# A change to a kernel

A Trainium2 kernel in raw Bass. Each change is traced through the code before it is run; then its result is given, and at the end why.

## The inputs

The reference program's inputs, by name, type and shape:

~~~text
L0_attn_x: float32 [4, 1024, 512]
L0_attn_wq: float32 [512, 512]
L0_attn_wk: float32 [512, 512]
L0_attn_wv: float32 [512, 512]
L0_attn_wo: float32 [512, 512]
L0_attn_bo: float32 [512]
L0_ffn_W1: float32 [2048, 512]
L0_ffn_b1: float32 [2048]
L0_ffn_W2: float32 [512, 2048]
L0_ffn_b2: float32 [512]
L1_attn_Wq: float32 [512, 512]
L1_attn_bq: float32 [512]
L1_attn_Wk: float32 [512, 512]
L1_attn_bk: float32 [512]
L1_attn_Wv: float32 [512, 512]
L1_attn_bv: float32 [512]
L1_attn_Wo: float32 [512, 512]
L1_attn_bo: float32 [512]
L1_ffn_W0: float32 [2048, 512]
L1_ffn_bias0: float32 [2048]
L1_ffn_W1: float32 [512, 2048]
L1_ffn_bias1: float32 [512]
~~~

## The kernel

This version passes the check below. Parts that the changes do not touch are left out, as marked.

~~~python
from contextlib import ExitStack
from dataclasses import dataclass
from dataclasses import dataclass
import numpy as np
import concourse.bass as bass
from concourse import mybir
F32 = mybir.dt.float32
F32R = mybir.dt.float32r
F16 = mybir.dt.float16
BF16 = mybir.dt.bfloat16
ALU = mybir.AluOpType
ACT = mybir.ActivationFunctionType
AX = mybir.AxisListType
P = 128
BATCH, SEQ, D, HID = 4, 1024, 512, 2048
HEADS = 16
HD = D // HEADS
KT = D // P
HT = HID // P
CH = 512
NCH = BATCH * SEQ // CH
CT = CH // P
GROUPS = D // P
HPG = P // HD
# ... lines 25 to 33 left out
class Phase(ExitStack):
# ... lines 35 to 37 left out
    def semaphore(self, name, start=0, by=None):
        handle = self.nc.alloc_semaphore(name=name)
        self.semaphores.append(handle)
        if start:
            (by or self.nc.gpsimd).sem_inc(handle, start)
        return handle
# ... lines 44 to 47 left out
def f32(ap):
    return ap.bitcast(F32)
# ... lines 50 to 54 left out
    def load(sp, first=0, last=len(jobs)):
        for n, (src, _, _) in list(enumerate(jobs))[first:last]:
# ... lines 57 to 60 left out
        for n, (_, hi, _) in enumerate(jobs):
            act.wait_ge(loaded[n % slots], 16 * (n // slots + 1))
            act.activation(hi, stage[:, n % slots, :], ACT.Copy).then_inc(hi_done, 1)
    def split_lo(dve, first=0, last=len(jobs)):
        for n, (_, hi, lo) in list(enumerate(jobs))[first:last]:
# ... lines 66 to 76 left out
def build_constants(nc, ctx):
    ident = ctx.enter_context(nc.sbuf_tensor("ident", [P, P], F32))
# ... lines 79 to 89 left out
class Scores:
# ... lines 91 to 112 left out
    def reduce_rows(self, dve, bank, junk, c, tile, g):
# ... lines 114 to 117 left out
        return dve.tensor_tensor_reduce(view(junk[:, 0:n]), bank, view(self.causal[:, SEQ - n:SEQ]), 1.0, FLOOR,
# ... lines 119 to 121 left out
    def negate_lo(self, dve, c):
        return dve.scalar_tensor_tensor(out=self.negmax[:, c, 1, :], in0=self.rowmax[:, c, :], scalar=-1.0,
# ... lines 124 to 130 stand in the diff
    PIECES, LENGTH = 12, 690
    STEP = (KT * HID - LENGTH) // (PIECES - 1)
    assert STEP * (PIECES - 1) + LENGTH == KT * HID and LENGTH >= STEP
    with Phase(nc) as ctx:
        sb = lambda n, s, d: ctx.enter_context(nc.sbuf_tensor(n, s, d))
        sem = ctx.semaphore
        w_hi = sb("p1_w_hi", [P, 3, KT, D], F32R)
        w_lo = sb("p1_w_lo", [P, 3, KT, D], F32R)
        xs = sb("p1_x", [P, KT, CH], F32)
        xT_hi = sb("p1_xT_hi", [P, 2, KT, CH], F32R)
        xT_lo = sb("p1_xT_lo", [P, 2, KT, CH], F32R)
# ... lines 142 to 149 left out
        jobs = [job for n, w in enumerate((wq, wk, wv)) for job in halves(w, w_hi[:, n, :, :], w_lo[:, n, :, :])]
        load_w, split_hi, split_lo, w_done, n_w = split_loader(nc, ctx, "p1_w", stage, jobs)
        const_done = sem("p1_const_done")
# ... lines 153 to 155 left out
        xt_lo = sem("p1_xt_lo")
        proj = sem("p1_proj")
# ... lines 158 to 163 stand in the diff
        w_max_turned, bound_step = sem("p1_w_max_turned"), sem("p1_bound_step")
        first_qk = [sem(f"p1_first_qk{u}") for u in range(2)]
# ... lines 166 to 168 left out
        x_v = x_t.rearrange("b (k p) (c t) -> b c p k t", p=P, c=2)
        raw_v = [w.rearrange("r n -> (r n)") for w in ffn_w]
        ENTRIES = [(0, t, g) for t in range(CT) for g in range(HPG)] + [(1, t, g) for t in range(CT) for g in range(HPG)]
# ... lines 172 to 184 left out
        with nc.Block() as block:
# ... lines 186 to 217 left out
            def _(sp):
# ... lines 219 to 222 left out
                def stores(b, u, last=False):
                    i = 0
                    for c in range(2):
# ... lines 226 to 233 left out
                        for t in range(CT):
# ... lines 235 to 237 left out
                            sp.dma_start(dst_v, v_out[:, t, :].rearrange("p (g e) -> p g e", g=GROUPS)).then_inc(v_stored[t], 16)
# ... lines 239 to 244 left out
                def all_stored(b):
                    for k in range(4):
                        sp.wait_ge(qk_stored[k], 1 + 64 * (b + 1))
                    for t in range(CT):
                        sp.wait_ge(v_stored[t], 1 + 32 * (b + 1))
                stores(0, None)
                all_stored(0)
                stores(1, 0)
                first.load_v(sp, v_dram, 0, 0, first_v)
                stores(2, 1)
# ... lines 255 to 260 stand in the diff
                sp.wait_ge(max_loaded, 16 * 2)
            @block.tensor
            def _(pe):
                pe.sem_inc(proj, 2 * OUTS)
                def scores(k):
                    c, tile, g = ENTRIES[k]
                    if k == 0:
                        pe.wait_ge(bound_step, 1)
                        for n in range(2):
                            mm = pe.transpose(psum[:, 0, n * P:(n + 1) * P], w_max_cols[:, n, :], ident[:, :])
                        mm.then_inc(w_max_turned, 1)
                        pe.wait_ge(first_qk[0], 16 * QK_LOADS)
                        pe.wait_ge(const_done, CONSTS)
# ... lines 274 to 281 left out
                    for k0 in range(0, n, keys):
                        bank = psum[:, k % 2 if c == 0 else k0 // keys, 0:keys]
                        mm = pe.matmul(bank, first.qst[0][0:3 * HD, c, g, tile * P:(tile + 1) * P],
                                       first.kst[0][0:3 * HD, g, k0:k0 + keys], start=True, stop=True)
                    mm.then_inc(s_ready, 1)
                def body(b, last):
                    for c in range(2):
                        pe.wait_ge(xt_lo, 8 * b + 4 * c + 4)
                        for o in range(OUTS):
# ... lines 291 to 299 left out
                            for kt in range(KT):
                                for part in range(3):
                                    xp = (xT_hi, xT_lo, xT_hi)[part]
# ... lines 303 to 309 left out
                                    mm = pe.matmul(bank, lhsT, rhs, start=(n == 0), stop=(n == 3 * KT - 1))
# ... lines 311 to 411 left out
class Projection:
    wo: object
    bo: object
    w_hi: object
    w_lo: object
    bias: object
# ... lines 418 to 423 stand in the diff
    x1: object
    xT_hi: object = None
    xT_lo: object = None
    def tile(self, pe, bank, o_hi, o_lo, t):
        tok = slice(t * P, (t + 1) * P)
# ... lines 429 to 435 stand in the diff
    KD = 3 * HD
    STEPS = [([(0, 0)], "seseeseeeeseevo"), ([(0, 1), (0, 3)], "sesessevo"),
# ... lines 438 to 441 left out
    N_STEPS = len(STEPS)
    HALF_ENDS = [3, N_STEPS]
    ST_PER_UNIT = HPG * N_STEPS
    first_query = lambda c, j: max(0, P * j - CH * c)
    def blocks_of(n):
        out = []
        for at, (c, j) in enumerate(STEPS[n][0]):
# ... lines 449 to 455 left out
    with Phase(nc) as ctx:
        sb = lambda n, s, d: ctx.enter_context(nc.sbuf_tensor(n, s, d))
        sem = ctx.semaphore
        kst, qst, vs, max_rows, bound = first.kst, first.qst, first.vs, first.max_rows, first.bound
        probs = sb("p2_probs", [P, 2, HPG, CH], F32)
        ones = sb("p2_ones", [P, HD], F32)
# ... lines 462 to 470 left out
        TERN_STEPS = 7
# ... lines 472 to 477 left out
        const_done = sem("p2_const_done")
# ... lines 479 to 486 left out
        st_ready = sem("p2_st_ready")
# ... lines 488 to 496 left out
        o_stored = after.o_stored
        w_stage = tmp[0:2]
        o_stage = [vs[0][:, :, :].rearrange("p t e -> p (t e)"), tmp[2]]
        bias_stage = first.causal[:, 0:D]
        FIRST_TERN_DONE = TERN_STEPS * (NU - 2) + TERN_STEPS
        w_loaded, oo_loaded = sem("p2_w_loaded"), sem("p2_oo_loaded")
# ... lines 503 to 508 stand in the diff
        BEHIND = 5
        ROUND = SHORT[:BEHIND] + [(0, 1, None, None)] + SHORT[BEHIND:] + LONG[:BEHIND] + [(1, 0, None, None)] + LONG[BEHIND:]
# ... lines 511 to 551 left out
        ENTRY_AT = [sum(entries_in(order) for _, order in STEPS[:n]) for n in range(N_STEPS + 1)]
        assert ENTRY_AT[N_STEPS] == PER_ROUND
        PARTS = 4
        AFTER = [HALF_ENDS[c] % N_STEPS for c in range(2)]
        FROM = [ENTRY_AT[n] + entries_in(STEPS[n][1].split("o")[0]) for n in AFTER]
# ... lines 557 to 565 left out
        with nc.Block() as block:
            @block.gpsimd
            def _(pool):
# ... lines 569 to 576 left out
                def ternarize(i, n, last):
                    w, out = raw[n], eighth(tern[:, n, :].rearrange("p (k n) -> p k n", k=n_rows[n]), n, i)
                    before = TERN_STEPS * (2 * i + n)
# ... lines 580 to 583 left out
                    pool.wait_ge(tern_step, before + 2)
                    pool.sem_inc(passed, 1)
                    pool.tensor_tensor(out, tiles(above[n], n), tiles(below[n], n), ALU.subtract).then_inc(tern_step, 1)
                    pool.wait_ge(tern_step, before + 3)
                    pool.sem_inc(passed, 1)
                    pool.tensor_tensor(tiles(below[n], n), tiles(w, n), f32(out), ALU.mult).then_inc(tern_step, 1)
                    pool.wait_ge(tern_step, before + 4)
# ... lines 591 to 593 left out
                def fold_kept(i, n, fold):
                    half = TW >> fold + 1
                    dst = below[n][:, 0:half] if half > KEPT else kept[:, n, bass.ds(i, 1), :].rearrange("p o k -> p (o k)")
# ... lines 597 to 604 stand in the diff
                    for s in range(2):
                        for n in range(N_STEPS):
                            if last and s == 1 and n == 0:
                                pool.wait_ge(s_used, S_RING + PER_ROUND * (NU - 1))
# ... lines 609 to 611 left out
                            for g in range(HPG):
                                for at, (c, j, q0, col) in enumerate(diagonal(n)):
                                    blk = probs[:, n % 2, g, col:col + P]
                                    if at == 0:
                                        pool.wait_ge(p_ready, 2 + 2 * ST_PER_UNIT * i + ST_PER_UNIT * s + HPG * n + g + 1)
                                        pool.sem_inc(passed, 1)
                                    pool.affine_select(out=blk, in_=blk, compare_op=ALU.is_ge, fill=0.0, base=0,
# ... lines 619 to 623 left out
            def _(sp):
# ... lines 625 to 633 left out
                def store(u, c):
                    sp.wait_ge(o_normed, 1 + 2 * u + c + 1)
                    sp.dma_start(o_dram[u, :, c * CH:(c + 1) * CH], o_out[:, c, :]).then_inc(o_stored[c], 16)
                def load_projection():
# ... lines 638 to 641 left out
                    sp.wait_ge(v_done, N_STEPS * (NU - 1))
                    for k in range(2):
                        src = o_dram[2 * k:2 * k + 2, :, 0:CH].rearrange("g p t -> p g t")
                        sp.dma_start(o_stage[k].rearrange("p (g t) -> p g t", t=CH), src).then_inc(oo_loaded, 16)
# ... lines 646 to 653 stand in the diff
                        u = 2 * i + s
                        end = last and s == 1
# ... lines 656 to 660 left out
                        if not last:
                            for c in range(2):
                                sp.wait_ge(p_ready, 2 + ST_PER_UNIT * u + HPG * (N_STEPS if c else HALF_ENDS[0] + CT))
# ... lines 664 to 666 left out
                        else:
                            sp.wait_ge(lo_done, 2)
                            sp.dma_start(after.o_in, o_dram[0:GROUPS, :, CH:2 * CH].rearrange("g p t -> p g t")).then_inc(next_loaded, 16)
# ... lines 670 to 676 left out
            def _(pe):
                def before(u, s, kind, n):
# ... lines 679 to 691 left out
                def score_entry(banks, e, u, s):
# ... lines 693 to 702 left out
                    for half, (bank, free, value) in enumerate(banks):
# ... lines 704 to 706 left out
                        mm = pe.matmul(psum[:, bank, 0:keys], qst[slot][0:KD, c, g, tile * P:(tile + 1) * P],
                                       kst[slot][0:KD, g, k0:k0 + keys], start=True, stop=True)
                    mm.then_inc(s_ready, 1)
                def scores_T(u, s, n, g):
# ... lines 711 to 716 left out
                    for c, j, q0, col in blocks_of(n):
                        mm = pe.matmul(psum[:, bank, col:col + CH - q0], kst[s][0:KD + 2, g, j * P:(j + 1) * P],
                                       qst[s][0:KD + 2, c, g, q0:CH], start=True, stop=True)
                    mm.then_inc(st_ready, 1)
                def with_v(u, s, n):
# ... lines 722 to 726 left out
                    pe.wait_ge(p_ready, 2 + ST_PER_UNIT * u + HPG * (n + 1))
                    if diagonal(n):
                        pe.wait_ge(p_masked, 2 * PER_UNIT * u + masks_to(n))
                    for c, j, q0, col in blocks_of(n):
                        for g in range(HPG):
                            mm = pe.matmul(O_BANK[g * HD:(g + 1) * HD, q0:CH], vs[s][:, j, g * HD:(g + 1) * HD],
                                           probs[:, n % 2, g, col:col + CH - q0], start=(n == half_at), stop=(n + 1 in HALF_ENDS))
# ... lines 734 to 741 stand in the diff
                        for g in range(HPG):
                            mm = pe.matmul(SUM_BANK[g * HD:(g + 1) * HD, q0:CH], ones[:, :],
                                           probs[:, n % 2, g, col:col + CH - q0], start=(n == half_at), stop=(n + 1 in HALF_ENDS))
                    mm.then_inc(ones_done, 1)
                def entry(u, s, k, end):
                    if not end:
# ... lines 748 to 750 left out
                        score_entry(before(u, s, "e", k), e, u, s)
                    elif k == turned(1):
                        score_entry(before(u, s, "e", k), LAST_ROUND, u, s)
                def step_in_order(u, s, n, end, behind=None):
                    head, k = 0, ENTRY_AT[n]
                    for what in STEPS[n][1]:
# ... lines 757 to 762 left out
                        elif behind and what == "v":
                            with_v(*behind)
# ... lines 765 to 770 stand in the diff
                    for n, step in enumerate(steps[:2 * N_STEPS]):
                        if n + 1 < len(steps):
# ... lines 773 to 778 left out
                pe.wait_ge(const_done, 2)
                pe.wait_ge(lo_done, 5)
                pe.wait_ge(p_ready, 2 + ST_PER_UNIT * NU)
                pe.wait_ge(s_used, S_RING + PER_ROUND * (NU - 1) + 1)
# ... lines 783 to 785 left out
            def _(act):
                act.sem_inc(p_ready, 2)
                act.sem_inc(o_read, 1)
                def evacuate(u, c):
                    act.wait_ge(v_done, N_STEPS * u + HALF_ENDS[c])
                    act.wait_ge(o_normed, 1 + 2 * u + c)
                    act.activation(o_raw[:, :], O_BANK, ACT.Copy).then_inc(o_read, 1)
                def exponentials(u, s, n):
                    col = first_column(n)
                    act.wait_ge(ones_done, N_STEPS * u + n + 1)
                    for g in range(HPG):
                        st = HPG * n + g
# ... lines 798 to 805 stand in the diff
                    for n, (u, s, step) in enumerate(steps[:2 * N_STEPS]):
                        if n + 1 < len(steps):
                            exponentials(*steps[n + 1])
# ... lines 809 to 814 stand in the diff
                    ahead, c, tile, g = e
                    unit = u + ahead
                    dve.wait_ge(s_ready, at + 1)
                    if tile is None:
                        dve.wait_ge(max_loaded[c], 1 + MAX_LOADS * unit)
                        dve.tensor_copy(max_rows[:, c, :], psum[0:2 * PER_UNIT, banks[0], 0:P]).then_inc(s_used, 1)
# ... lines 821 to 885 left out
                def body(i, last):
                    for s in range(2):
# ... lines 888 to 895 left out
                        entries(u, s, TO[1], FROM[0])
                        normalize_between(u, 0, u, s, FROM[0])
# ... lines 898 to 901 left out
                                normalize(u, 1, part)
                        else:
# ... lines 904 to 909 stand in the diff
        self.psum, self.first, self.size, self.turns = psum, first, size, per_iter // size
        self.filled = [ctx.semaphore(f"{name}_filled{k}", 1 + len(range(k, before, size)), nc.vector) for k in range(size)]
        self.freed = [ctx.semaphore(f"{name}_freed{k}", 1, nc.tensor) for k in range(size)]
    def bank(self, m):
        return self.psum[:, self.first + m % self.size, :]
    def wait_free(self, pe, it, m):
        self.wait_freed(pe, m % self.size, it * self.turns + m // self.size)
    def wait_full(self, eng, it, m):
        self.wait_filled(eng, m % self.size, it * self.turns + m // self.size + 1)
    def wait_filled(self, eng, bank, n):
        eng.wait_ge(self.filled[bank], 1 + n)
    def wait_freed(self, eng, bank, n):
        eng.wait_ge(self.freed[bank], 1 + n)
    def fill(self, ins, m):
        return ins.then_inc(self.filled[m % self.size], 1)
    def free(self, ins, m):
        return ins.then_inc(self.freed[m % self.size], 1)
def partials(pe, bank, terms):
    for n, (lhsT, rhs) in enumerate(terms):
        mm = pe.matmul(bank, lhsT, rhs, start=(n == 0), stop=(n == len(terms) - 1))
    return mm
class LayerNorm:
    FROM = 2 * CT
    def __init__(self, nc, ctx, name):
        sem = lambda k: ctx.semaphore(f"{name}_{k}")
# ... lines 935 to 939 left out
        self.summed, self.got_stats, self.got_mean = sem("summed"), sem("got_stats"), sem("got_mean")
# ... lines 941 to 954 left out
    def find_statistics(self, dve, n, src):
        for t in range(CT):
            self.statistics_of(dve, n, t, src)
        self.aggregate(dve, n)
    def statistics_of(self, dve, n, t, src):
        dve.wait_ge(self.summed, self.FROM + n * CT + t + 1)
        dve.bn_stats(self.stats[:, t, :], src(t)).then_inc(self.got_stats, 1)
    def aggregate(self, dve, n):
        dve.wait_ge(self.got_stats, n * CT + CT)
        dve.sem_inc(self.passed, 1)
        for t in range(CT):
            dve.bn_aggr(self.meanvar[:, t, :], self.stats[:, t, :]).then_inc(self.got_mean, 1)
    def normalize_tiles(self, dve, n, src, dst):
        dve.wait_ge(self.got_rstd, n + 1)
        for t in range(CT):
            dve.tensor_scalar(dst(t), src(t), self.meanvar[:, t, 0:1], self.rstd[:, t:t + 1],
                              ALU.subtract, ALU.mult).then_inc(self.normed, 1)
def rows(vec):
    return vec.rearrange("(o n) -> o n", o=1).to_broadcast([P, vec.shape[0]])
def phase_out0(nc, psum, ident, x, o_dram, x1_dram, tern, kept, alpha, got, ffn0_b1, b1c):
    NT = tern.shape[2]
    PIECES = 4
# ... lines 977 to 984 stand in the diff
        squares = sb("p3_squares", [P, NT // PIECES], F16)
        counts = sb("p3_counts", [P, 2, PIECES], F32)
        totals = sb("p3_totals", [P, 4], F32)
        per_count = sb("p3_per_count", [P, 4], F32)
        ln = LayerNorm(nc, ctx, "p3_ln")
        banks = Banks(nc, ctx, "p3_bank", psum, 0, 8, 2 * CT, before=CT)
# ... lines 991 to 997 stand in the diff
        turned, xt_hi, xt_lo = sem("p3_turned"), sem("p3_xt_hi"), sem("p3_xt_lo")
        stored = got.x1_stored
        x_v = x.rearrange("b (c t p) d -> b c p t d", c=2, p=P)
        def load_o(eng, b, c):
            src = o_dram[bass.ds(4 * b, GROUPS), :, c * CH:(c + 1) * CH].rearrange("g p t -> p g t")
            eng.dma_start(o_in[c], src).then_inc(o_loaded[c], 16)
        def later_batches(eng, body):
            with eng.Fori(0, BATCH - 2) as b:
                body(b, False)
            body(BATCH - 2, True)
        with nc.Block() as block:
            @block.sync
            def _(sp):
# ... lines 1011 to 1013 left out
                def body(b, last):
                    for c in range(2):
                        if not last:
                            sp.wait_ge(ln.summed, ln.FROM + 8 * b + 4 * c + 4)
                            sp.dma_start(xs[:, c, :, :], x_v[b + 1, c]).then_inc(x_loaded[c], 16)
                        elif c == 0:
                            sp.wait_ge(o_lo_done, 2 * BATCH)
                            sp.wait_ge(stored[0], 1 + 16 * b)
                            sp.dma_start(got.x1, x1_dram[0].rearrange("(t p) d -> p t d", p=P)).then_inc(next_loaded, 16)
                        sp.wait_ge(ln.normed, 8 * b + 4 * c + 4)
                        sp.dma_start(x1_dram[2 * b + c].rearrange("(t p) d -> p t d", p=P), x1[:, c, :, :]).then_inc(stored[c], 16)
                batches(sp, body)
                sp.wait_ge(b1_loaded, 16)
            @block.gpsimd
            def _(pool):
                ln.setup(pool)
                def body(b, last):
                    for c in range(2):
                        ln.pool_part(pool, 2 * b + c)
                batches(pool, body)
            @block.scalar
            def _(act):
                def count(n, q):
                    part = f32(tern[:, n, q * NT // PIECES:(q + 1) * NT // PIECES])
# ... lines 1038 to 1050 stand in the diff
                        banks.wait_filled(act, CT * c + CT - 1, b + 1)
                        act.activation(o_hi[c], o_in[c], ACT.Copy).then_inc(o_hi_done, 1)
                        if not last:
                            act.wait_ge(o_lo_done, 2 * b + c + 3)
                            load_o(act, b + 2, c)
# ... lines 1056 to 1058 left out
                later_batches(act, body)
                for k in range(KT):
                    act.wait_ge(turned, k + 1)
# ... lines 1062 to 1078 stand in the diff
                        for t in range(CT):
                            m = CT * c + t
                            pe.wait_ge(ln.summed, ln.FROM + 8 * b + m + 1)
                            banks.fill(got.tile(pe, banks.bank(m), o_hi[c], o_lo[c], t), m)
                later_batches(pe, body)
                pe.wait_ge(next_loaded, 16)
                for k in range(KT):
                    pe.wait_ge(ln.summed, ln.FROM + 8 * (BATCH - 1) + k + 1)
                    for t in range(CT):
                        mm = pe.transpose(psum[:, k, t * P:(t + 1) * P], got.x1[:, t, k * P:(k + 1) * P], ident[:, :])
                    mm.then_inc(turned, 1)
# ... lines 1090 to 1115 stand in the diff
                            next_x()
                        ln.normalize_tiles(dve, 2 * b + c, tile, tile)
                def next_x():
                    dve.wait_ge(counted, 2 * PIECES)
                    dve.tensor_reduce(totals[:, 2:4], counts[:, :, :], AX.X, ALU.add).then_inc(reduced, 1)
                    for k in range(KT):
                        dve.wait_ge(xt_hi, k + 1)
                        dve.tensor_tensor(got.xT_lo[:, k, :], psum[:, k, :], f32(got.xT_hi[:, k, :]), ALU.subtract).then_inc(xt_lo, 1)
# ... lines 1124 to 1129 left out
                dve.tensor_tensor(alpha[:, :], psum[:, 0, 0:2], per_count[:, 2:4], ALU.mult).then_inc(alpha_step, 1)
def phase_ffn0(nc, psum, ident, tern, kept, alpha, b1c, b2, got, x1_dram, y_dram, y_stored, after):
# ... lines 1132 to 1138 stand in the diff
        xT_lo = [got.xT_lo, sb("p4_xT_lo", [P, KT, CH], F32R)[:, :, :]]
        BL = 32
        pieces, turned = got.x1.rearrange("p t d -> p (t d)"), after.x1
# ... lines 1142 to 1144 left out
        ys = after.ys[:, 1, :].rearrange("p (t d) -> p t d", t=CT)
        max_cols = sb("p4_max_cols", [P, P], F32)
# ... lines 1147 to 1153 stand in the diff
        bias_loaded, x_loaded, cleared = sem("p4_bias_loaded"), sem("p4_x_loaded"), sem("p4_cleared")
        x_turned = sem("p4_x_turned")
        xt_hi, xt_lo = sem("p4_xt_hi", KT, nc.vector), sem("p4_xt_lo", 2 + KT, nc.tensor)
# ... lines 1157 to 1163 left out
        with nc.Block() as block:
            @block.sync
            def _(sp):
                sp.dma_start(b2r[:, :], rows(b2)).then_inc(bias_loaded, 16)
                for c in range(2):
                    sp.wait_ge(got.x1_stored[c], 1 + 16 * BATCH)
# ... lines 1170 to 1206 left out
            def _(act):
# ... lines 1208 to 1211 left out
                def body(b, last):
                    for c in range(2):
                        for t in range(HT):
# ... lines 1215 to 1223 left out
                            H.wait_freed(act, m % 2, HT * b + m // 2 + 1)
                            act.activation(h_hi[:, t % 2, :], h[:, t % 2, :], ACT.Copy).then_inc(hh_done, 1)
                            if HT // 2 < t <= HT // 2 + KT and not (c and last):
                                x_hi(b + c, 1 - c, t - HT // 2 - 1)
                            if t == HT // 4 and not last:
                                act.wait_ge(w_loaded[c], 16 * b + 16)
                                act.activation(w_half(after.w_hi, b, c), w_stage[:, c, :], ACT.Copy).then_inc(w_hi_done, 1)
                batches(act, body)
            @block.tensor
            def _(pe):
                def hidden(b, c, t):
                    if t == 0:
# ... lines 1236 to 1244 stand in the diff
                        for a in range(CT):
                            m = CT * c + a
                            if t == 0:
                                Y.wait_free(pe, b, m)
                            tok = slice(a * P, (a + 1) * P)
                            for part, src in enumerate((h_hi, h_lo)):
                                mm = pe.matmul(Y.bank(m), src[:, t % 2, tok], tern2[:, t, :], start=(t == 0 and part == 0),
                                               stop=(t == HT - 1 and part == 1))
                            if t == HT - 1:
                                Y.fill(mm, m)
                        if t < HT - 1:
                            mm.then_inc(h_used, 1)
# ... lines 1257 to 1342 left out
    def hidden(self, pe, bank, c, t):
        return partials(pe, bank, [(w[k][:, t * P:(t + 1) * P], self.xT[:, c, k, :]) for k in range(KT) for w in (self.w0_hi, self.w0_lo)])
def phase_linear_attention(nc, psum, ident, got, y_dram, y_stored, x1_dram, wo, bq, bk, bv, bo, decay_row, decay_col, residual, x3_dram, after):
    TT = SEQ // P
    EXT = P + HPG
    with Phase(nc) as ctx:
        sb = lambda n, s, d: ctx.enter_context(nc.sbuf_tensor(n, s, d))
        sem = ctx.semaphore
# ... lines 1351 to 1354 left out
        w_hi = [got.w_hi[:, n, :, :] for n in range(3)] + [wo_hi]
        w_lo = [got.w_lo[:, n, :, :] for n in range(3)] + [wo_lo]
        ys, x1, quant = got.ys, got.x1, got.quant
# ... lines 1358 to 1369 left out
        bias = sb("p5_bias", [P, 3, D], F32)
# ... lines 1371 to 1376 left out
        A = Banks(nc, ctx, "p5_abank", psum, 0, 4, 4 + 2 * TT + 4 * KT)
# ... lines 1378 to 1393 left out
        x2_biased, next_loaded = sem("p5_x2_biased"), sem("p5_next_loaded")
# ... lines 1395 to 1405 left out
        tok = lambda t: slice(t * P, (t + 1) * P)
        by_tile = lambda ap: ap.rearrange("p (t d) -> p t d", t=CT)
        tiles = lambda ap: ap.rearrange("(t p) d -> p t d", p=P)
        chunk = lambda ap, c: ap[:, CT * c:CT * c + CT, :]
# ... lines 1410 to 1413 left out
        with nc.Block() as block:
# ... lines 1415 to 1646 left out
            def _(dve):
# ... lines 1648 to 1678 left out
                def body(b, last):
# ... lines 1680 to 1721 left out
                    for t in range(TT):
# ... lines 1723 to 1731 left out
                        for half in range(2):
                            for g in range(2):
# ... lines 1734 to 1736 left out
                                ins = dve.tensor_tensor(heads(o_tok[:, t, at:at + P]), heads(halves[half][:, g, 0:P]),
# ... lines 1738 to 1762 left out
def phase_ffn1(nc, psum, b1, got, x3_dram, out):
    with Phase(nc) as ctx:
        sb = lambda n, s, d: ctx.enter_context(nc.sbuf_tensor(n, s, d))
        sem = ctx.semaphore
# ... lines 1767 to 1781 left out
        ln = LayerNorm(nc, ctx, "p6_ln")
        H = Banks(nc, ctx, "p6_hbank", psum, 0, 2, 2 * HT, before=1)
        h_done, h_used = sem("p6_h_done", 2, nc.tensor), sem("p6_h_used", 1)
        Y = Banks(nc, ctx, "p6_ybank", psum, 4, CT, 2 * CT)
# ... lines 1786 to 1793 left out
        stored = sem("p6_stored", 1, nc.vector)
        with nc.Block() as block:
# ... lines 1796 to 1863 left out
            def _(pe):
                def hidden(b, c, t):
                    if t == 0:
                        pe.wait_ge(x_ready, KT * (2 * b + c))
                    m = HT * c + t
                    H.wait_free(pe, b, m)
                    H.fill(got.hidden(pe, H.bank(m), c, t), m)
                def body(b, last):
                    def to_y(c, t):
# ... lines 1873 to 1875 left out
                        for a in range(CT):
# ... lines 1877 to 1879 left out
                            for part, w in enumerate((w1_hi, w1_lo)):
                                mm = pe.matmul(Y.bank(m), h[:, t % 2, a * P:(a + 1) * P], w(t), start=(t == 0 and part == 0),
# ... lines 1882 to 1939 left out
def same_place(nc, stack, one, other, side="left"):
    with ExitStack() as alone:
        first = alone.enter_context(nc.sbuf_tensor(*one, side=side))
    return first, stack.enter_context(nc.sbuf_tensor(*other, side=side))
def build_program(nc, x, x_t, l0_wq, l0_wk, l0_wv, l0_wo, l0_bo, f0_w1, f0_b1, f0_w2, f0_b2,
# ... lines 1945 to 1947 left out
    q_dram = nc.dram_tensor("q_parts", [groups, 2, P, SEQ], F32)
    k_dram = nc.dram_tensor("k_parts", [groups, 2, P, SEQ], F32)
    v_dram = nc.dram_tensor("v_rows", [groups, SEQ, P], F32)
    o_dram = nc.dram_tensor("attention_out", [groups, P, SEQ], F32)
    x1_dram = nc.dram_tensor("x1", [NCH, CH, D], F32)
# ... lines 1953 to 1955 left out
    with Phase(nc) as ctx:
        psum = ctx.enter_context(nc.psum_tensor("psum", [P, 8, CH], F32))
        y_stored = ctx.semaphore("y_stored", 1, nc.sync)
        handed = ctx.enter_context(ExitStack())
        ident = build_constants(nc, ctx)
        few = lambda n, s: ctx.enter_context(nc.sbuf_tensor(n, s, F32, side="right"))
        alpha, b1c, b0c = few("alpha", [P, 2]), few("ffn0_b1", [P, HT]), few("ffn1_b0", [P, HT])
        ident16 = ctx.enter_context(nc.sbuf_tensor("ident16", [P, P], F16, side="right"))
        few("level", [P, (nc.sbuf_top - nc.sbuf_base) % LINE // 4])
        with ExitStack() as layer0:
            sb = lambda n, s, d: layer0.enter_context(nc.sbuf_tensor(n, s, d))
            ffn_w = (f0_w1, f0_w2)
# ... lines 1968 to 1992 stand in the diff
            longer.close()
            far = lambda n, s, d: handed.enter_context(nc.sbuf_tensor(n, s, d, side="right"))
            w_hi = far("la_w_hi", [P, 3, KT, D], F32R)
            raw_lo, w_lo = same_place(nc, handed, ("ffn1_w0_raw", [P, 3, HID], F32), ("la_w_lo", [P, 3, KT, D], F32R), "right")
            ys, w0_3 = same_place(nc, handed, ("la_y", [P, 2, CT * D], F32), ("ffn1_w0_3", [P, 2, HID], F32R), "right")
            after = Handover(l1_wqkv, w_hi, w_lo, ys, far("la_x1", [P, CT * D], F32), far("la_quant", [P, 3], F32))
            phase_ffn0(nc, psum, ident, tern, kept, alpha, b1c, f0_b2, projection, x1_dram, y_dram, y_stored, after)
        sb = lambda n, s, d: ctx.enter_context(nc.sbuf_tensor(n, s, d))
        x2, w1_first = same_place(nc, ctx, ("la_x2", [P, SEQ // P, D], F32), ("ffn1_w1_first", [P, 2, LastLayer.FIRST, D], F32R))
        x3_first, xT, shared_rows = sb("ffn1_x3", [P, CT * D], F32), sb("ffn1_xT", [P, 2, KT, CH], F32R), sb("ffn1_rows", [P, SEQ // P, D], F32)
        w0_tiles = [[w[:, k, :, :].rearrange("p k n -> p (k n)") for k in range(3)] + [w0_3[:, n, :]] for n, w in enumerate((after.w_hi, after.w_lo))]
        w0_raw = [raw_lo[:, k, :] for k in range(3)] + [after.ys[:, 1, :]]
        last = LastLayer(f1_w0, f1_w1, f1_b0, *w0_tiles, w1_first[:, 0, :, :], w1_first[:, 1, :, :], w0_raw, x2[:, LastLayer.FIRST:, :], x2,
                         [x3_first[:, :], after.x1[:, :]], xT, shared_rows, b0c[:, :], ident16, [ctx.semaphore(f"x3_stored{c}", 1, nc.sync) for c in range(2)])
# ... lines 2007 to 2035 left out
~~~

## The check

Each version is built for the chip and then run in the instruction-level simulator with its race detector on. The run must end, and the outputs must be finite and agree with the reference within bounds. A version can fail by a data race, a semaphore race, a deadlock, NaN or inf, wrong values, a read of memory that it has not written, or a refusal by the build. The simulator fills memory that was never written with NaN and refuses most reads of bytes that still belong to an earlier tile.

## Change 1, to the kernel above

~~~diff
--- before.py
+++ after.py
@@ -124,7 +124,7 @@
                                         in1=f32(self.negmax[:, c, 0, :]), op0=ALU.mult, op1=ALU.subtract)
     def turn(self, pe, bank, c, ident):
         return pe.transpose(bank, f32(self.negmax[:, c, :, :]).rearrange("p a n -> p (a n)"), ident[:, :])
-def phase_qkv0(nc, psum, ident, x_t, wq, wk, wv, q_dram, k_dram, v_dram, ffn_w, first, qk_stored, v_stored):
+def phase_qkv0(nc, psum, ident, x_t, wq, wk, wv, q_dram, k_dram, v_dram, ffn_w, first):
     OUTS = 2 * GROUPS + CT
     PER_UNIT = HPG * CT
     QK_LOADS = 12
@@ -158,6 +158,8 @@
         qk_hi = sem("p1_qk_hi")
         qk_lo = sem("p1_qk_lo", 8, nc.tensor)
         v_copied = sem("p1_v_copied")
+        qk_stored = [sem(f"p1_qk_stored{k}", 1, nc.scalar) for k in range(4)]
+        v_stored = [sem(f"p1_v_stored{t}", 1, nc.scalar) for t in range(CT)]
         raw_loaded = [sem(f"p1_raw_loaded{n}") for n in range(2)]
         passed = sem("p1_passed")
         piece_done = sem("p1_piece_done", 2)
@@ -255,6 +257,7 @@
                 sp.wait_ge(piece_done, 2 + 2 * PIECES)
                 first.load_v(sp, v_dram, 1, 1, first_v)
                 stores(3, None, True)
+                all_stored(3)
                 for u in range(2):
                     sp.wait_ge(first_qk[u], 16 * QK_LOADS)
                 sp.wait_ge(first_v, 16 * 2)
@@ -418,6 +421,8 @@
     ones: object
     o_hi: object
     o_lo: object
+    next_hi: object
+    next_lo: object
     o_in: object
     o_stored: object
     x1_stored: object
@@ -429,7 +434,10 @@
         return partials(pe, bank, [(self.ones, self.bias)] + [
             (o[:, k, tok], w[:, k, :]) for k in range(KT)
             for o, w in ((o_hi, self.w_hi), (o_lo, self.w_hi), (o_hi, self.w_lo))])
-def phase_attention(nc, psum, ident, q_dram, k_dram, v_dram, o_dram, ffn_w, first, qkv_stored, tern, kept, tmp, after):
+    def hidden(self, pe, bank, xT_hi, xT_lo, tern1, t):
+        w = tern1.rearrange("p (k n) -> p k n", k=KT)
+        return partials(pe, bank, [(w[:, k, t * P:(t + 1) * P], xp[:, k, :]) for k in range(KT) for xp in (xT_hi, xT_lo)])
+def phase_attention(nc, psum, ident, q_dram, k_dram, v_dram, o_dram, ffn_w, first, tern, kept, tmp, after):
     NU = BATCH * GROUPS
     DOWN = SEQ // P
     PER_UNIT = HPG * CT
@@ -503,6 +511,7 @@
         bias_cleared, bias_loaded = sem("p2_bias_cleared"), sem("p2_bias_loaded")
         hi_done, lo_done = sem("p2_hi_done"), sem("p2_lo_done")
         next_loaded = sem("p2_next_loaded")
+        next_hi, next_lo = sem("p2_next_hi"), sem("p2_next_lo")
         O_BANK, SUM_BANK = psum[:, 6, :], psum[:, 7, :]
         SHORT = [(1, 0, t, g) for t in range(CT) for g in range(HPG)]
         LONG = [(1, 1, t, g) for t in range(CT) for g in range(HPG)]
@@ -597,8 +606,6 @@
                     pool.wait_ge(tern_step, TERN_STEPS * (2 * i + n) + 4 + fold)
                     pool.sem_inc(passed, 1)
                     pool.tensor_tensor(dst, below[n][:, 0:half], below[n][:, half:2 * half], ALU.add).then_inc(tern_step, 1)
-                for stored, value in qkv_stored:
-                    pool.wait_ge(stored, value)
                 for n in range(2):
                     load_raw(0, n)
                 def body(i, last):
@@ -646,8 +653,6 @@
                     sp.wait_ge(bias_cleared, 1)
                     for row in (0, HD):
                         sp.dma_start(bias_stage[row:row + 1, :], after.bo.rearrange("(o n) -> o n", o=1)).then_inc(bias_loaded, 16)
-                for stored, value in qkv_stored:
-                    sp.wait_ge(stored, value)
                 load_max(0, 1, turned(1))
                 def body(i, last):
                     for s in range(2):
@@ -734,8 +739,6 @@
                     mm.then_inc(v_done, 1)
                 def with_ones(u, s, n):
                     half_at = 0 if n < HALF_ENDS[0] else HALF_ENDS[0]
-                    if isinstance(u, int) and n == 0:
-                        pe.wait_ge(const_done, 1)
                     if n == half_at:
                         pe.wait_ge(sum_read, 2 * u + blocks_of(n)[0][0] + 1)
                     for c, j, q0, col in blocks_of(n):
@@ -765,6 +768,7 @@
                         elif behind and what == "o":
                             with_ones(*behind)
                 pe.sem_inc(ones_done, 2)
+                pe.wait_ge(const_done, 1)
                 step_in_order(0, 0, 0, False)
                 def body(i, last):
                     steps = pair_steps(i, last)
@@ -798,8 +802,6 @@
                         act.wait_ge(st_ready, ST_PER_UNIT * u + st + 1)
                         act.activation(probs[:, n % 2, g, col:CH], psum[:, banks_of(s, "s", st)[0], col:CH], ACT.Exp,
                                        scale=SM_SCALE).then_inc(p_ready, 1)
-                for stored, value in qkv_stored:
-                    act.wait_ge(stored, value)
                 exponentials(0, 0, 0)
                 def body(i, last):
                     steps = pair_steps(i, last)
@@ -809,6 +811,10 @@
                         if step + 1 in HALF_ENDS:
                             evacuate(u, HALF_ENDS.index(step + 1))
                 half(act, body)
+                act.wait_ge(next_loaded, 16)
+                act.wait_ge(st_ready, ST_PER_UNIT * NU)
+                for k in range(GROUPS):
+                    act.activation(after.next_hi[:, k, :], after.o_in[:, k, :], ACT.Copy).then_inc(next_hi, 1)
             @block.vector
             def _(dve):
                 def maximum(at, banks, e, u):
@@ -904,6 +910,9 @@
                             entries(u + 1, 1 - s, 0, FROM[1])
                             normalize_between(u, 1, u + 1, 1 - s, FROM[1])
                 half(dve, body)
+                for k in range(GROUPS):
+                    dve.wait_ge(next_hi, k + 1)
+                    dve.tensor_tensor(after.next_lo[:, k, :], after.o_in[:, k, :], f32(after.next_hi[:, k, :]), ALU.subtract).then_inc(next_lo, 1)
 class Banks:
     def __init__(self, nc, ctx, name, psum, first, size, per_iter, before=0):
         assert per_iter % size == 0
@@ -977,8 +986,7 @@
     with Phase(nc) as ctx:
         sb = lambda n, s, d: ctx.enter_context(nc.sbuf_tensor(n, s, d))
         sem = ctx.semaphore
-        o_hi = [got.o_hi, sb("p3_o_hi", [P, GROUPS, CH], F32R)[:, :, :]]
-        o_lo = [got.o_lo, sb("p3_o_lo", [P, GROUPS, CH], F32R)[:, :, :]]
+        o_hi, o_lo = [got.o_hi, got.next_hi], [got.o_lo, got.next_lo]
         o_in = [sb("p3_o", [P, GROUPS, CH], F32)[:, :, :], got.o_in]
         xs = sb("p3_x", [P, 2, CT, D], F32)
         x1 = sb("p3_x1", [P, 2, CT, D], F32)
@@ -991,7 +999,6 @@
         b1_loaded, next_loaded = sem("p3_b1_loaded"), sem("p3_next_loaded")
         o_loaded = [sem("p3_o_loaded0", 16, nc.scalar), sem("p3_o_loaded1", 16, nc.scalar)]
         x_loaded = [sem(f"p3_x_loaded{c}") for c in range(2)]
-        first_hi, first_lo = sem("p3_first_hi"), sem("p3_first_lo")
         o_hi_done, o_lo_done = sem("p3_o_hi_done", 2, nc.vector), sem("p3_o_lo_done", 2, nc.tensor)
         counted, reduced, alpha_step = sem("p3_counted"), sem("p3_reduced"), sem("p3_alpha_step")
         summed_up = sem("p3_summed_up")
@@ -1038,13 +1045,10 @@
                     if n + q > 0:
                         act.wait_ge(counted, PIECES * n + q)
                     act.activation(squares[:, :], part, ACT.Square, accum_out=counts[:, n, q:q + 1]).then_inc(counted, 1)
-                for k in range(GROUPS):
-                    act.activation(o_hi[1][:, k, :], o_in[1][:, k, :], ACT.Copy).then_inc(first_hi, 1)
                 for c in range(2):
                     act.wait_ge(got.o_stored[c], 1 + 16 * BATCH * GROUPS)
-                load_o(act, 1, 0)
-                act.wait_ge(first_lo, GROUPS)
-                load_o(act, 1, 1)
+                for c in range(2):
+                    load_o(act, 1, c)
                 def body(b, last):
                     for c in range(2):
                         act.wait_ge(o_loaded[c], 16 * b + 32)
@@ -1062,17 +1066,8 @@
                     act.activation(got.xT_hi[:, k, :], psum[:, k, :], ACT.Copy).then_inc(xt_hi, 1)
             @block.tensor
             def _(pe):
-                tok = lambda t: slice(t * P, (t + 1) * P)
-                for k in range(GROUPS):
-                    pe.wait_ge(first_lo, k + 1)
-                    for t in range(CT):
-                        m = CT + t
-                        if k == 0:
-                            pe.matmul(banks.bank(m), got.ones, got.bias, start=True, stop=False)
-                        for n, (o, w) in enumerate(((o_hi, got.w_hi), (o_lo, got.w_hi), (o_hi, got.w_lo))):
-                            mm = pe.matmul(banks.bank(m), o[1][:, k, tok(t)], w[:, k, :], start=False, stop=(k == GROUPS - 1 and n == 2))
-                        if k == GROUPS - 1:
-                            banks.fill(mm, m)
+                for t in range(CT):
+                    banks.fill(got.tile(pe, banks.bank(CT + t), o_hi[1], o_lo[1], t), CT + t)
                 def body(b, last):
                     for c in range(2):
                         pe.wait_ge(o_lo_done, 2 * b + c + 3)
@@ -1090,26 +1085,33 @@
                 pe.wait_ge(reduced, 2)
                 pe.wait_ge(xt_lo, 1)
                 pe.matmul(psum[:, 0, 0:4], f32(got.ones), totals[:, :], start=True, stop=True).then_inc(summed_up, 1)
+                pe.wait_ge(xt_lo, KT)
+                pe.wait_ge(ln.summed, ln.FROM + 8 * BATCH)
+                got.hidden(pe, psum[:, CT, :], got.xT_hi, got.xT_lo, tern[:, 0, :], 0)
+                for _ in range(18):
+                    pe.transpose(psum[:, 6, 0:P], ident[:, :], ident[:, :])
             @block.vector
             def _(dve):
                 def o_split(b, c):
                     dve.wait_ge(o_hi_done, 2 * b + c + 1)
                     dve.tensor_tensor(o_lo[c], o_in[c], f32(o_hi[c]), ALU.subtract).then_inc(o_lo_done, 1)
                 dve.sem_inc(ln.summed, ln.FROM)
-                for k in range(GROUPS):
-                    dve.wait_ge(first_hi, k + 1)
-                    dve.tensor_tensor(o_lo[1][:, k, :], o_in[1][:, k, :], f32(o_hi[1][:, k, :]), ALU.subtract).then_inc(first_lo, 1)
                 dve.tensor_reduce(totals[:, 0:2], kept[:, :, :, :].rearrange("p n i k -> p n (i k)"), AX.X, ALU.add).then_inc(reduced, 1)
                 def body(b, last):
                     for c in range(2):
                         dve.wait_ge(x_loaded[c], 16 * b + 16)
                         dve.wait_ge(stored[c], 1 + 16 * b)
+                        tile = lambda t: x1[:, c, t, :]
                         for t in range(CT):
                             m = CT * c + t
                             banks.wait_full(dve, b, m)
                             dve.tensor_tensor(x1[:, c, t, :], banks.bank(m), xs[:, c, t, :], ALU.add).then_inc(ln.summed, 1)
-                        tile = lambda t: x1[:, c, t, :]
-                        ln.find_statistics(dve, 2 * b + c, tile)
+                            if last and c == 1:
+                                ln.statistics_of(dve, 2 * b + c, t, tile)
+                        if last and c == 1:
+                            ln.aggregate(dve, 2 * b + c)
+                        else:
+                            ln.find_statistics(dve, 2 * b + c, tile)
                         if not last:
                             o_split(b + 1, c)
                         elif c == 1:
@@ -1132,7 +1134,6 @@
     with Phase(nc) as ctx:
         sb = lambda n, s, d: ctx.enter_context(nc.sbuf_tensor(n, s, d))
         sem = ctx.semaphore
-        tern1 = tern[:, 0, :].rearrange("p (k n) -> p k n", k=KT)
         tern2 = tern[:, 1, :].rearrange("p (k n) -> p k n", k=HT)
         b2r = sb("p4_b2", [P, D], F32)
         xT_hi = [got.xT_hi, sb("p4_xT_hi", [P, KT, CH], F32R)[:, :, :]]
@@ -1147,7 +1148,7 @@
         w_stage = kept.rearrange("p n i k -> p n (i k)")
         y_abs = sb("p4_y_abs", [P, CT + 2], F32)
         Y = Banks(nc, ctx, "p4_ybank", psum, 0, CT, 2 * CT)
-        H = Banks(nc, ctx, "p4_hbank", psum, 4, 2, 2 * HT)
+        H = Banks(nc, ctx, "p4_hbank", psum, 4, 2, 2 * HT, before=1)
         max_bank = psum[:, 6, 0:P]
         passed = sem("p4_passed")
         next_loaded = sem("p4_next_loaded")
@@ -1236,9 +1237,7 @@
                         pe.wait_ge(xt_lo, 2 + 8 * b + 4 * c + 4)
                     m = HT * c + t
                     H.wait_free(pe, b, m)
-                    H.fill(partials(pe, H.bank(m), [
-                        (tern1[:, k, t * P:(t + 1) * P], xp[c][:, k, :]) for k in range(KT) for xp in (xT_hi, xT_lo)]), m)
-                hidden(0, 0, 0)
+                    H.fill(got.hidden(pe, H.bank(m), xT_hi[c], xT_lo[c], tern[:, 0, :], t), m)
                 def body(b, last):
                     def to_y(c, t):
                         pe.wait_ge(hl_done, 2 + 2 * HT * b + HT * c + t + 1)
@@ -1968,25 +1967,23 @@
             longer, scores = ExitStack(), ExitStack()
             far = lambda n, s, d, stack=scores: stack.enter_context(nc.sbuf_tensor(n, s, d, side="right"))
             kst0, qst0 = far("kst0", [P, HPG, SEQ], F32R, longer), far("qst0", [P, 2, HPG, CH], F32R, longer)
-            kst1, qst1 = far("kst1", [P, HPG, SEQ], F32R), far("qst1", [P, 2, HPG, CH], F32R)
+            kst1, qst1 = far("kst1", [P, HPG, SEQ], F32R, longer), far("qst1", [P, 2, HPG, CH], F32R)
             first = Scores([kst0, kst1], [qst0, qst1], [far(f"v{k}", [P, SEQ // P, P], F32) for k in range(2)],
                            far("junk", [P, 2, SEQ], BF16), far("rowmax", [P, 2, HPG * CT], F32), far("negmax", [P, 2, 2, HPG * CT], F32R),
                            far("max_rows", [2 * HPG * CT, 2, P], F32), far("causal", [P, SEQ], F32), far("bound", [P, 2, 3], F32))
-            qk_stored = [ctx.semaphore(f"qk_stored{k}", 1, nc.scalar) for k in range(4)]
-            v_stored = [ctx.semaphore(f"v_stored{t}", 1, nc.scalar) for t in range(CT)]
-            phase_qkv0(nc, psum, ident, x_t, l0_wq, l0_wk, l0_wv, q_dram, k_dram, v_dram, ffn_w, first, qk_stored, v_stored)
-            qkv_stored = [(s, 1 + 64 * BATCH) for s in qk_stored] + [(s, 1 + 32 * BATCH) for s in v_stored]
+            phase_qkv0(nc, psum, ident, x_t, l0_wq, l0_wk, l0_wv, q_dram, k_dram, v_dram, ffn_w, first)
             tern = sb("tern", [P, 2, KT * HID], F32R)
             kept = sb("kept", [P, 2, 8, KT * HID // 64], F32)
             pieces = sb("pieces", [P, 2, SEQ], F32)
             bias, ones = sb("out0_bias", [P, D], F32R), sb("out0_ones", [P, D], F32R)
             more = scores.enter_context(nc.sbuf_tensor("more", [P, 4, SEQ], F32))
             tmp = [pieces[:, k, :] for k in range(2)] + [more[:, k, :] for k in range(4)]
-            w_parts = kst0[:, :, :].rearrange("p (a h) t -> p a (h t)", a=2).rearrange("p a (k n) -> p a k n", k=KT)
+            in_two = lambda kst: kst[:, :, :].rearrange("p (a h) t -> p a (h t)", a=2).rearrange("p a (k n) -> p a k n", k=KT)
+            w_parts, next_o = in_two(kst0), in_two(kst1)
             chunk = pieces[:, :, :].rearrange("p a (g t) -> p (a g) t", t=CH)
             projection = Projection(l0_wo, l0_bo, w_parts[:, 0, :, :], w_parts[:, 1, :, :], bias[:, :], ones[:, 0:P], qst0[:, 0, :, :], qst0[:, 1, :, :],
-                                    chunk, [ctx.semaphore(f"o_stored{c}", 1, nc.sync) for c in range(2)], [ctx.semaphore(f"x1_stored{c}", 1, nc.sync) for c in range(2)], chunk)
-            phase_attention(nc, psum, ident, q_dram, k_dram, v_dram, o_dram, ffn_w, first, qkv_stored, tern, kept, tmp, projection)
+                                    next_o[:, 0, :, :], next_o[:, 1, :, :], chunk, [ctx.semaphore(f"o_stored{c}", 1, nc.sync) for c in range(2)], [ctx.semaphore(f"x1_stored{c}", 1, nc.sync) for c in range(2)], chunk)
+            phase_attention(nc, psum, ident, q_dram, k_dram, v_dram, o_dram, ffn_w, first, tern, kept, tmp, projection)
             scores.close()
             projection.xT_hi, projection.xT_lo = [sb(f"ffn0_xT_{n}", [P, KT, CH], F32R)[:, :, :] for n in ("hi", "lo")]
             phase_out0(nc, psum, ident, x, o_dram, x1_dram, tern, kept, alpha, projection, f0_b1, b1c)
~~~

### Trace

1. The diff, hunk by hunk.
- phase_qkv0 signature loses `qk_stored, v_stored`; eight semaphores are made inside its Phase with start 1 by nc.scalar.
- SP gains `all_stored(3)`.
- Projection gains `next_hi`, `next_lo` and a `hidden` method.
- phase_attention loses `qkv_stored` and its waits on Pool, SP and ACT, and gains semaphores next_hi and next_lo.
- PE's `const_done` wait moves from `with_ones` to before the first step.
- ACT and DVE gain a tail that splits `after.o_in` into views of kst1.
- phase_out0 drops p3_o_hi, p3_o_lo and its own first split; PE starts with four whole tiles.
- phase_out0's PE tail gains `hidden` into bank 4 and 18 transposes into bank 6.
- DVE interleaves the last chunk's statistics with its sums.
- phase_ffn0: `H` gets `before=1`, `hidden(0, 0, 0)` goes, `tern1` goes.
- kst1 moves to stack `longer`; Projection's arguments change.

2. Stores of phase 1. The old waits asked for `1 + 64 * BATCH` = 257 and `1 + 32 * BATCH` = 129. `all_stored(3)` asks for 1 + 64·4 = 257 and 1 + 32·4 = 129, the same totals. Could a DMA count reach them without the start increment? 256 is below 257, so the start is included. SP passes this wait only after every store has landed, then leaves the Block. Are phase 2's loads then ordered behind it? They start in the next Block, after SP has left the first. The join at a Block's end is not printed, but phase 3 already depends on it: DVE's `tensor_reduce` reads `kept`, which Pool wrote in phase 2, with no semaphore. The new semaphores are defined before the Block's closures use them.

3. `pe.wait_ge(const_done, 1)` before `step_in_order(0, 0, 0, False)`. Could it wait for something PE has yet to do? The increments are in left-out lines. The threshold is one, and the tail waits for 2. What it guards is `ones`, a constant, and `behind` is None in that first step, so no `with_ones` runs before the wait. Nothing printed makes the first increment depend on scores.

4. Shape and lifetime of the new operand. kst1 is [128, 4, 1024] F32R, 16 KiB per partition. `in_two` gives p a (h t) = [128, 2, 2048], then [128, 2, 4, 512]. `next_o[:, 0, :, :]` is [128, 4, 512], matching o_in's (a g) by 512. Allocation order stays kst0, qst0, kst1, qst1, so stack `longer` lies wholly below `scores`, and `scores.close()` keeps kst1. Phase 3 holds 16 KiB more for kst1 and drops two tensors of 4·512·4 = 8 KiB each: no net growth. `longer.close()` comes before the ffn0 allocations, and nothing after phase 3 uses next_hi or next_lo.

5. Is kst1 still read when ACT overwrites it? The last unit is u = 15, s = 1, slot 1, so its scores read kst[1]. ACT issues `wait_ge(st_ready, ST_PER_UNIT * NU)`. Each (n, g) of `scores_T` adds 1, so a unit adds HPG·N_STEPS and the last matmul group of unit 15 brings exactly that value. `score_entry` reads of slot 1 belong to unit 14's round (`ahead` = 1) and were issued earlier. In the end unit only `LAST_ROUND` at `turned(1)` remains, by its name and the round's `(…, None, None)` entries a turn, which reads negmax; its branch in `score_entry` is partly left out. The Trainium skill's TensorE page states that matmuls start and complete in program order, so the last st_ready covers earlier kst reads. DVE writes next_lo after `next_hi` k+1, which follows that wait.

6. Source of the split. `after.o_in` is loaded by SP after `lo_done` 2, with next_loaded += 16. The `else` sits under `for s`; does it run twice, making 16 ambiguous? Lines 664 to 666, which decide this, are left out. Two unguarded DMAs to one destination would already be an unordered write pair in the kernel that passes, so the printed evidence favours one DMA. With one DMA, 16 is its full count, as the skill's DMA page requires.

7. Circular wait? ACT waits for next_loaded after its whole body, all `evacuate` calls included. SP's store of unit 15 needs o_normed, from DVE, from o_read, already issued by ACT. `lo_done` 2 comes from elsewhere; ACT's printed code makes neither hi_done nor lo_done. DVE waits for next_hi only after `half(dve, body)`. No edge runs back from the tail into a body. All new operands are SBUF: ACT Copy from F32 to F32R, and a DVE subtract with two full-partition inputs starting in quadrant 0.

8. Phase 3 start. Removing the `first_lo` wait before `load_o(act, 1, 1)` lets the DMA overwrite got.o_in. Its readers now lie in phase 2's tail, behind the join. Batch 0's c = 1 tiles go to banks 4 to 7: `banks.fill` makes filled = 2, and DVE's `wait_full(0, 4)` asks 1 + 0 + 0 + 1 = 2. ACT rewrites o_hi[1] only after `wait_filled(7, 1)`, which asks 2, set by the fourth tile. o_split waits o_hi_done 2·1+1+1 = 4 (start 2, then c = 0, c = 1), so o_lo[1] is also free by then. A middle trip, b = 1, c = 0: o_lo_done wanted 2·1+0+3 is unchanged code.

9. Is next_lo visible to PE at phase 3's first tile? Nobody waits for `next_lo` 4 inside phase 2. The comparable case is got.xT_lo: its last xt_lo increments had no waiter in the earlier phase 3, yet ffn0's PE read it with an xt_lo start pre-set. The same join carries next_lo.

10. PE tail. It waits `xt_lo` KT and `ln.summed` 8 + 32 = 40. DVE gives FROM = 8, then 8 per batch; the last is tile m = 7. So banks 4 to 7 have been read before `hidden` writes bank 4 and the transposes write bank 6. DVE's alpha read uses bank 0, separate. xT_hi is covered because each xT_lo subtract waited for xt_hi. Does DVE need PE first? `next_x` precedes `normalize_tiles`, and alpha needs `summed_up`, issued before the new waits. No cycle.

11. Statistics. For n = 7, `statistics_of` waits 8 + 28 + t + 1; after tile t of b = 3, c = 1 the count is 8 + 24 + 4 + t + 1, equal. Overwriting `stats` follows chunk 6's `got_rstd`, which `normalize_tiles(6)` waited for. `aggregate` waits 32. `tile` is now bound before use.

12. ffn0. filled[0] starts 1 + len(range(0, 1, 2)) = 2 and filled[1] at 1. ACT's first wait_full asks 2, met by the pre-filled bank 4. The next fill of bank 4 is m = 2, which waits freed ≥ 2. The old call filled before the body, so the body still begins at m = 1. Term order (k, then hi and lo) and stationary slices are identical. The skipped wait for xt_lo 6 was already met by the start 2 + KT = 6; c = 1 waits 10.

13. Weighing. No printed line yields a fault. The riskiest new access is ACT writing kst1 as next_hi, closed by `act.wait_ge(st_ready, ST_PER_UNIT * NU)`. Residual doubt lies in the omitted SP lines around the o_in load and in the const_done producer. The forecast is a pass.

Verdict before the run: it passes the check (chance of passing: 86 in 100).

### Result

The version failed with a data race.

~~~text
RaceCondition: Single-core race (core 0)
WRITE(p4_y_abs) without proper synchronization with prior op READ(p3_x1) that updates x1_stored0 to 65, but this WRITE only waited on x1_stored0 >= 49 since its last clear or decrement (32 increments before that are not counted). The prior op is SDMA packets on HWDGE queue of SP (qSPDynamicHW) engines 0,1,2,3,4,5,6,7,8,9,10,11,12,13,14,15 (#429 on engine 0).
Prior Instruction I-5793 :  SP DMACopy wait:S[p3_ln_normed]>=28 out=[dt.float32@x1_set+1572864:[[512, 128], [65536, 4], [1, 512]]] in=[dt.float32@p3_x1_set:[[4096, 128], [512, 4], [1, 512]]] queue=qSPDynamicHW mode=Copy oob_is_err=True cce_op=AluOpType.bypass single_packet=False ant_dge_precooked=True  update:S[x1_stored0]+=16
Current Instruction I-8948 : DVE Memset out=[dt.float32@p4_y_abs_set:[[6, 128], [1, 6]]] mode=Const constant=0  update:S[p4_cleared]++1
~~~

## Trying a fix

The prior op is SP's phase 3 store of x1[:, 0] for batch 3: normed 28 is 24 + 4, and it brings x1_stored0 to 1 + 16·4 = 65. DVE's memset of p4_y_abs knows only 49, the 1 + 16·3 awaited before batch 3. SP leaves phase 3 after b1_loaded. Phase 4's printed wait for 65 orders SP's own loads, not DVE. Dropping p3_o_hi and p3_o_lo lowers p3_x1 by 16 KiB, from likely 40 to 24 KiB above the phase's base, so later phase 4 tensors now reuse its bytes. The join must cover the pending read. SP waiting for both stores before leaving phase 3 covers every new tenant, and x1[:, 1] with x1_stored1 likewise; a wait before the left-out memset would protect one tensor.

~~~diff
--- before.py
+++ after.py
@@ -1032,4 +1032,6 @@
                 batches(sp, body)
                 sp.wait_ge(b1_loaded, 16)
+                for c in range(2):
+                    sp.wait_ge(stored[c], 1 + 16 * BATCH)
             @block.gpsimd
             def _(pool):
~~~

Each half has four stores, so both counts reach 65, and SP issued all of them before waiting: no circular wait arises. The join then orders both reads of p3_x1 before any phase 4 write. No space or count changes, and phase 4's own waits for 65 stay valid. The remaining risk is a second fault behind this one, such as bank 4's handover from `hidden` or left-out phase 4 lines; it is modest. Chance of passing: 87 in 100.

The patched version passed the check.

The run confirms that the two waits close the reported race, though the patched version was not run on a chip. The patch cures the fault, and gives up any overlap of these last stores with phase 4's start. The wait on `stored[1]` was not tested alone. Of a wait on DVE ahead of the memset, "would protect one tensor" is too narrow, since it would order DVE's later writes too. The 40 and 24 KiB given above are plain sums of printed sizes; which tensors reuse those bytes is partly a guess at left-out declarations.

## Why change 1 failed

The deciding rule is that an engine's own progress, and leaving a Block, say nothing of a DMA on an HWDGE queue, such as SP's, still reading SBUF. The Trainium skill's DMA page supports it: only the full completion semaphore shows that a DMA has finished. In the passing kernel the distance between the store's source and phase 4's early tensors was likely the protection. On a chip the store could pick up overwritten bytes; how often is not run.

The trace in hindsight. Step 4's arithmetic holds, but the step stopped too early. It weighed "two tensors of 4·512·4 = 8 KiB each: no net growth" as a space total and did not ask what the removal does to addresses. kst1 is on the right side, while the two tensors stood on the left, ahead of `p3_o`, `p3_x` and `p3_x1`.

Steps 2 and 9 relied on the Block join. For phase 1's stores step 2 rightly had SP wait first; no step asked the same of phase 3's stores on `stored[c]`. The printed sizes `[P, 2, CT, D]`, `[P, GROUPS, CH]` and the uses `h_hi[:, t % 2, tok]` would have pointed to the overlap, although the declarations of the h buffers are left out. Step 13 is false where it says that no printed line yields a fault: SP's printed part of phase 3 ends at `sp.wait_ge(b1_loaded, 16)`, with no wait for the last stores. It also looked for the remaining doubt in the o_in load and the const_done producer, where the fault was not. In the patched version SP waits for both stores before that join.

To carry over. When a change removes or moves a buffer in a phase, recompute the addresses of the buffers allocated after it. For each one that a DMA may still be reading or writing at the phase's end, find the wait for its full count that comes before any engine's write to a later tensor on the same bytes.
